# A change to a kernel

A Trainium2 kernel in Tile. Each change is traced through the code before it is run; then its result is given, and at the end why.

## The inputs

From the reference program:

~~~python
kernel_name = 'mk_pixart_resid_d2_seqx_r4_76b3ec'
~~~

The reference program's inputs, by name, type and shape:

~~~text
x: float32 [1, 2048, 256]
ctx_1024: float32 [1, 1601, 256]
condB_tau: float32 [1]
fside_BxS2_0: float32 [1, 1601]
condB_pt: float32 [1]
_lenS2: int32 [1]
L0_xcond_Wq: float32 [256, 256]
L0_xcond_bq: float32 [256]
L0_xcond_Wk: float32 [256, 256]
L0_xcond_bk: float32 [256]
L0_xcond_Wv: float32 [256, 256]
L0_xcond_bv: float32 [256]
L0_xcond_Wo: float32 [256, 256]
L0_xcond_bo: float32 [256]
L0_ffn_router_w: float32 [8, 256]
L0_ffn_router_b: float32 [8]
L0_ffn_expert_w: float32 [8, 256, 256]
L0_ffn_expert_b: float32 [8, 256]
L1_xcond_W_a: float32 [256, 256]
L1_xcond_W_c: float32 [256, 512]
L1_ffn_slot_init: float32 [64, 256]
L1_ffn_w1: float32 [512, 128]
L1_ffn_b1: float32 [128]
L1_ffn_w2: float32 [128, 64]
L1_ffn_b2: float32 [64]
L1_ffn_tau: float32 [1]
L1_ffn_Wih: float32 [768, 256]
L1_ffn_Whh: float32 [768, 256]
L1_ffn_bih: float32 [768]
L1_ffn_bhh: float32 [768]
L1_ffn_wq: float32 [256, 64]
L1_ffn_bq: float32 [64]
L1_ffn_wk: float32 [256, 64]
L1_ffn_bk: float32 [64]
L1_ffn_wv: float32 [256, 256]
L1_ffn_bv: float32 [256]
L1_ffn_ln_g: float32 [256]
L1_ffn_ln_b: float32 [256]
L1_ffn_wvp: float32 [256, 256]
L1_ffn_bvp: float32 [256]
L1_ffn_wo: float32 [256, 256]
L1_ffn_bo: float32 [256]
~~~

## The kernel

This version passes the check below. Parts that the changes do not touch are left out, as marked.

~~~python
from contextlib import ExitStack
import numpy as np
import concourse.bass as bass
import concourse.tile as tile
from concourse import mybir
from concourse.masks import make_identity
from concourse._compat import with_exitstack
F32 = mybir.dt.float32
F32R = mybir.dt.float32r
BF16 = mybir.dt.bfloat16
I32 = mybir.dt.int32
AF = mybir.ActivationFunctionType
ALU = mybir.AluOpType
AX = mybir.AxisListType
PSUM = bass.MemoryType.PSUM
P = 128
T = 2048
D = 256
S = 1601
NT = T // P
LB = 512
NLB = T // LB
TPB = LB // P
NS = (S + P - 1) // P
H = 16
E = D // H
HP = 32
NG = 4
NE = 8
NSLOT = 64
NW = 64
NK = NW + 1
EPS = 1e-5
HR, W = 64, 3
ROW_OFF, ROW_SHIFT = W * E, W * E + 2
NROW = 3 * E + 4
VW = E + 1
SP = 1608
# ... lines 39 to 44 stand in the diff
def body(ctx: ExitStack, tc: tile.TileContext, a: dict, out: bass.AP):
    nc = tc.nc
    keep = ctx.enter_context(tc.tile_pool(name="keep", bufs=1))
    work = [ctx.enter_context(tc.tile_pool(name="work", bufs=1))]
    x_sb = keep.tile([P, NT, D], F32, name="x_sb")
    def load(pool, name, cols, engine=None, rows=P, **kw):
        src = a[name]
        n = src.shape[0] // rows
        t = pool.tile([rows, n, cols], F32, name=name + "_sb", **kw)
        (engine or nc.sync).dma_start(t, src.rearrange("(c p) n -> p c n", p=rows))
        return t
    def load_rows(pool, name, rows=P, engine=None):
        t = pool.tile([rows, a[name].shape[0]], F32, name=name + "_b")
        (engine or nc.gpsimd).dma_start(t, a[name].partition_broadcast(rows))
        return t
    ident = keep.tile([P, P], F32, name="ident")
    make_identity(nc, ident)
    mhalf = keep.tile([P, 4], F32, name="mhalf")
    nc.gpsimd.memset(mhalf, -0.5)
    def layer_norm_stats(src, n, rows=P):
        stats = work[0].tile([P, 4, 6], F32, name="ln_stats")
        mv = work[0].tile([P, 4, 2], F32, name="ln_mv")
        for i in range(n):
            nc.vector.bn_stats(stats[:rows, i, :], src[:, i, :])
        for i in range(n):
            nc.vector.bn_aggr(mv[:rows, i, :], stats[:rows, i, :])
        ve = work[0].tile([P, 4], F32, name="ln_ve")
        nc.vector.tensor_scalar_add(ve[:rows, :n], mv[:rows, :n, 1], EPS)
        rstd = work[0].tile([P, 4], F32, name="ln_rstd")
        nc.gpsimd.tensor_tensor(rstd[:rows, :n], ve[:rows, :n], mhalf[:rows, :n], ALU.pow)
        return mv, rstd
    def layer_norm_apply(src, dst, i, stats, rows=P):
        mv, rstd = stats
        nc.vector.tensor_scalar(
            dst[:, i, :], src[:, i, :], mv[:rows, i, 0:1], rstd[:rows, i : i + 1],
            ALU.subtract, ALU.mult,
        )
    def layer_norm(src, dst, n, rows=P):
        stats = layer_norm_stats(src, n, rows)
        for i in range(n):
            layer_norm_apply(src, dst, i, stats, rows)
    def transpose_block(xn, dst, ps_pool, tag):
        for c in range(2):
            ps = ps_pool.tile([P, LB], F32, tag=tag, name="tr_ps")
            for t in range(TPB):
                nc.tensor.transpose(
                    ps[:, t * P : (t + 1) * P], xn[:, t, c * P : (c + 1) * P], ident
                )
            if c == 0:
                nc.vector.tensor_copy(dst[:, c, :], ps)
            else:
                nc.scalar.copy(dst[:, c, :], ps)
    xnT = keep.tile([P, 2, LB], F32, name="xnT")
    ew = keep.tile([P, 2, NE * D], F32, name="expert_wT_sb")
    rw = keep.tile([P, 2, NE], F32, name="router_wT_sb")
    rb = keep.tile([P, NE], F32, name="router_b_b")
    eb = keep.tile([NE, D], F32, name="eb")
    rev = keep.tile([P, 1, NE], F32, name="rev")
    gate_0 = keep.tile([P, TPB, NE], F32, name="gate_0")
    def load_experts():
        nc.sync.dma_start(ew, a["expert_wT"].rearrange("(c p) n -> p c n", p=P))
        nc.sync.dma_start(rw, a["router_wT"].rearrange("(c p) n -> p c n", p=P))
        nc.sync.dma_start(rb, a["router_b"].partition_broadcast(P))
        nc.sync.dma_start(eb, a["expert_b"])
        rev_i = work[0].tile([P, 1, NE], I32, name="rev_i", bufs=1)
        nc.gpsimd.iota(rev_i, pattern=[[0, 1], [-1, NE]], base=NE, channel_multiplier=0)
        nc.vector.tensor_copy(rev, rev_i)
    def route(xT, ps, pool, gate):
        n = gate.shape[1]
        full = [P, n, NE]
        for t in range(n):
            for c in range(2):
                nc.tensor.matmul(
                    ps[:, t, :], xT[:, c, t * P : (t + 1) * P], rw[:, c, :],
                    start=c == 0, stop=c == 1,
                )
        lg = pool.tile([P, TPB, NE], F32, name="r_lg")[:, :n]
        nc.vector.tensor_tensor(lg, ps, rb.unsqueeze(1).to_broadcast(full), ALU.add)
        mx = pool.tile([P, TPB, 1], F32, name="r_mx")[:, :n]
        nc.vector.tensor_reduce(mx, lg, AX.X, ALU.max)
        d = pool.tile([P, TPB, NE], F32, name="r_d")[:, :n]
        nc.vector.tensor_tensor(d, lg, mx.to_broadcast(full), ALU.subtract)
        nc.scalar.activation(d, d, AF.Exp)
        yield
        w = pool.tile([P, TPB, 1], F32, name="r_w")[:, :n]
        nc.vector.tensor_reduce(w, d, AX.X, ALU.add)
        nc.vector.reciprocal(w, w)
        nc.vector.tensor_tensor(d, lg, mx.to_broadcast(full), ALU.is_equal)
        nc.vector.tensor_tensor(d, d, rev.to_broadcast(full), ALU.mult)
        at = pool.tile([P, TPB, 1], F32, name="r_at")[:, :n]
        nc.vector.tensor_reduce(at, d, AX.X, ALU.max)
        nc.vector.tensor_tensor(gate, d, at.to_broadcast(full), ALU.is_equal)
        nc.vector.tensor_tensor(gate, gate, w.to_broadcast(full), ALU.mult)
        yield
    with (
# ... lines 140 to 146 stand in the diff
        kt = [kt_all[:, g] for g in range(NG)]
        v = att.tile([P, NS, H * VW + HP - VW + 1], F32, name="v")
        nq = 3
        qt = [att.tile([P, 2, LB], F32R, name=f"qt{n}") for n in range(nq)]
        ql = [att.tile([P, 2, LB], F32R, name=f"ql{n}") for n in range(nq)]
        hi_lo = [att.tile([P, LB], F32R, name=f"q{w}") for w in ("hi", "lo")]
        kb_all = att.tile([P, NG, 2, SP], BF16, name="kb")
        kb = [kb_all[:, g] for g in range(NG)]
        qb = [att.tile([P, 2, LB], BF16, name=f"qb{n}") for n in range(2)]
        one_two = [att.tile([P, LB], BF16, name=f"qp{w}") for w in range(2)]
        xn = att.tile([P, TPB, D], F32, name="xn")
        def raw(t):
            return t.bitcast(F32) if t.dtype == F32R else t
        k_rows = [dram.tile([P * W, SP], BF16, name=f"k_rows{n}") for n in range(2)]
        q_rows = [
            [
                [dram.tile([P * W, LB], t, name=f"q_rows{b}{n}{t == BF16:d}") for n in range(2)]
                for b in range(2)
            ]
            for t in (F32, BF16)
        ]
        def store_rows(rows, at, t, span=slice(None)):
            dst = rows.rearrange("(p w) s -> p w s", w=W)[:, at, span]
            src = raw(t)[:, span].unsqueeze(1)
            nc.sync.dma_start(dst, src.to_broadcast([P, dst.shape[1], dst.shape[2]]))
        def head_rows(rows, g, h):
            n = 2 * E * W
            at = h * HR * W + (g % 2) * n
            return rows[at : at + n, :].rearrange("(l r) s -> r l s", l=2)
        def fetch_rows(dst, rows, g):
            for h in range(2):
# ... lines 178 to 210 stand in the diff
                nc.vector.tensor_reduce(
                    neg, self.mx.rearrange("p a t c h -> p a t h c"), AX.X, ALU.max,
                    negate=True,
                )
                view = neg.rearrange("p a t h -> p t a h")
                nc.vector.tensor_copy(nsp[:, :, :, :, 0].bitcast(F32R), view)
                nc.vector.tensor_tensor(
                    nsp[:, :, :, :, 1], view, nsp[:, :, :, :, 0], ALU.subtract
                )
            def turned(self):
                q = qt[self.u % nq]
                ps = small()
                nT = att.tile([8, LB], F32, name="nT")
                for t in range(TPB):
                    nc.tensor.transpose(
                        ps[:8, t * P : (t + 1) * P],
                        self.nsp[:, t].rearrange("p a h w -> p (a h w)"), ident,
                    )
                nc.scalar.copy(nT, ps[:8, :])
                for pl in range(2):
                    for h in range(2):
                        r = h * HR + ROW_SHIFT
                        nc.sync.dma_start(
                            raw(q[r : r + 2, pl, :]),
                            nT[(pl * 2 + h) * 2 : (pl * 2 + h) * 2 + 2, :],
                        )
        def first_part(hi, ps, bias):
            nc.scalar.activation(hi, ps, AF.Identity, bias=bias)
        def second_part(lo, hi, ps, bias):
            nc.vector.scalar_tensor_tensor(lo, ps, bias, raw(hi), ALU.add, ALU.subtract)
# ... lines 241 to 247 stand in the diff
            cols = att.tile([P, 7], F32, name="cols")
            d = proj.tile([P, DP], F32, name="d")
            def load_ctx(engine, half, c):
                s0, sn = half * 2 * CH, (2 * CH, S - 2 * CH)[half]
                engine.dma_start(ctxT[:, c, s0 : s0 + sn], ctxT_in[:, c, s0 : s0 + sn])
            def load_x(engine, lb):
                ts = slice(lb * TPB, (lb + 1) * TPB)
                engine.dma_start(x_sb[:, ts, :], x_in[:, ts, :])
            nc.scalar.dma_start(cols, a["cols"])
            wk = load(proj, "WkT_h", D)
            load_ctx(nc.scalar, 0, 1)
            load_ctx(nc.sync, 0, 0)
            load_x(nc.scalar, 0)
            nc.sync.dma_start(d, a["delta"])
            load_ctx(nc.sync, 1, 0)
            load_ctx(nc.scalar, 1, 1)
            wq = load(att, "WqT_h", D, nc.scalar)
            wv = load(proj, "WvT", D)
            bk, bq, bv = cols[:, 0:2], cols[:, 2:4], cols[:, 4:6]
            nc.gpsimd.memset(ctxT[:, :, S:], 0.0)
            nc.gpsimd.memset(qb[1], 1.0)
            for n in range(nq):
                nc.gpsimd.memset(raw(qt[n]), 1.0)
                nc.gpsimd.memset(raw(ql[n]), 0.0)
            tau4 = proj.tile([P, 1], F32, name="tau4")
            nc.vector.tensor_scalar_mul(tau4, cols[:, 6:7], 0.25)
            nc.vector.tensor_scalar_mul(bk, bk, tau4)
            nc.vector.tensor_scalar_mul(wk, wk, tau4)
            pick = x_sb[:, 3 * TPB : 3 * TPB + 2, :].rearrange("p t d -> p (t d)")
            pick = pick.bitcast(BF16).rearrange("p (k l r) -> p k l r", k=4, l=2)
            nc.vector.memset(pick, 0.0)
            picked = pick.rearrange("p k l (h r) -> p k l h r", h=2)
            from_ident = ident.rearrange("p (h r) -> p h r", h=2)
            for k, ws in enumerate(((0, 1), (2,), (0, 2), (1,))):
                for w in ws:
                    for pl in range(2):
                        nc.vector.tensor_copy(
                            picked[:, k, pl, :, w : W * E : W],
                            from_ident[:, :, pl * E : (pl + 1) * E],
                        )
            pick_off = proj.tile([2, P], BF16, name="pick_off")
            nc.vector.memset(pick_off, 0.0)
            at_off = slice(ROW_OFF, ROW_OFF + 2)
            nc.vector.tensor_copy(
                pick_off.rearrange("p (h r) -> p h r", h=2)[:, :, at_off],
                ident[:2, :2].unsqueeze(1).to_broadcast([2, 2, 2]),
            )
            units = x_sb[:, 3 * TPB + 2, :]
            less_f = proj.tile([P, P], F32R, name="less_f")
            less_b = units[:, 0 : P // 2].bitcast(BF16)
            more_b = units[:, P // 2 : P].bitcast(BF16)
            nc.vector.tensor_scalar_mul(less_f, ident, -1.0)
# ... lines 300 to 302 left out
            nc.vector.tensor_reduce(ones, from_ident[:, :, at_off], AX.XY, ALU.add)
# ... lines 304 to 318 left out
            def fetch_offsets(rows, dst, g0, g1):
                n = rows.shape[0]
                for h in range(2):
                    r = h * HR + ROW_OFF
                    nc.sync.dma_start(
                        raw(dst[r : r + n, g0:g1]).rearrange("r g l s -> r (g l) s"),
                        rows[:, :SP].unsqueeze(1).to_broadcast([n, 2 * (g1 - g0), SP]),
# ... lines 326 to 332 left out
            def keys(n, half, part, ps):
                s0 = (half * 2 + part) * CH
                for c in range(2):
                    nc.tensor.matmul(
                        ps[:, part, :CH], wk[:, c, n * P : (n + 1) * P],
                        ctxT[:, c, s0 : s0 + CH], start=c == 0, stop=c == 1,
                    )
            def pieces(t, half):
                return t[:, half * 2 * CH : (half + 1) * 2 * CH].rearrange(
                    "p (k s) -> p k s", k=2
                )
            def first_keys(n, half, ps, hi):
                first_part(pieces(hi, half), ps[:, :, :CH], bk[:, n : n + 1])
            def second_keys(n, half, ps, hi, lo):
                second_part(
                    pieces(lo, half), pieces(hi, half), ps[:, :, :CH], bk[:, n : n + 1]
                )
            def store_search_keys(n, span=slice(None)):
                store_rows(k_rows[n], slice(0, 2), k1, span)
                store_rows(k_rows[n], slice(2, 3), k2, span)
            def fetch_search_keys(g):
                fetch_rows(kb[g], k_rows[g // 2], g)
            def spread(g):
                hi, lo = khi_of[g // 2], klo_of[g // 2]
                for w, t in ((1, hi), (2, hi), (0, lo)):
                    for h in range(2):
                        for pl in range(2):
                            f = h * HR + (2 * (g % 2) + pl) * E
                            nc.sync.dma_start(
                                raw(kt[g][h * HR + w : h * HR + W * E : W, pl, :]),
# ... lines 363 to 376 left out
            def block(lb):
                xb = x_sb[:, lb * TPB : (lb + 1) * TPB, :]
                rstd_of = []
                def stats():
                    rstd_of.append(layer_norm_stats(xb, TPB))
# ... lines 382 to 387 left out
                for c in range(2):
                    def turned(c=c):
                        ps = small()
# ... lines 391 to 393 left out
                    yield turned
                for n in range(2):
                    def project(n=n):
                        ps = small()
# ... lines 398 to 414 left out
            def store_queries(lb, n):
                search, rows = q_rows[1][lb % 2][n], q_rows[0][lb % 2][n]
                store_rows(search, slice(0, W, 2), one_two[0])
                store_rows(search, slice(1, 2), one_two[1])
                store_rows(rows, slice(0, 2), hi_lo[0])
                store_rows(rows, slice(2, 3), hi_lo[1])
            def take(ps, weights, part, stop=True):
                nc.tensor.matmul(
                    ps, weights, part, start=False, stop=stop, skip_group_check=True
                )
            def all_parts(ps, b):
                for t in (one_two, hi_lo):
                    first_part(t[0], ps, b)
                take(ps, less_b, one_two[0])
                first_part(one_two[1], ps, b)
                take(ps, more_b, one_two[0], False)
                take(ps, less_f, hi_lo[0])
# ... lines 432 to 434 left out
            def single():
                turns.append(0)
                if len(turns) % 2:
                    return ps_x.tile([P, LB], F32, tag="px", name="x_ps")
                return small()
            def pick_piece(c, pl):
                ps = single()[:, :CH]
                s0 = c * CH
                for k, t in enumerate((k1, k2)):
                    nc.tensor.matmul(
                        ps, pick[:, k, pl, :], t[:, s0 : s0 + CH], start=k == 0, stop=False
                    )
                nc.tensor.matmul(ps, pick_off, off_r[:, s0 : s0 + CH], start=False, stop=True)
                nc.scalar.copy(kb[0][:, pl, s0 : s0 + CH], ps)
            def pick_keys(half, pl, scalar):
                ps = big()
                for part in range(2):
                    s0 = (half * 2 + part) * CH
                    for k, t in enumerate((k1, k2)):
                        nc.tensor.matmul(
                            ps[:, part, :CH], pick[:, k, pl, :], t[:, s0 : s0 + CH],
                            start=k == 0, stop=False,
                        )
                    nc.tensor.matmul(
                        ps[:, part, :CH], pick_off, off_r[:, s0 : s0 + CH],
                        start=False, stop=True,
                    )
                dst = pieces(kb[0][:, pl, :], half)
                if scalar:
                    nc.scalar.copy(dst, ps[:, :, :CH])
                else:
                    nc.vector.tensor_copy(dst, ps[:, :, :CH])
            kept_q = []
            def pick_queries(ps, b):
                first_part(one_two[0], ps, b)
                second_part(one_two[1], one_two[0], ps, b)
                kept_q.append((ps, b))
                pick_keys(1, 0, True)
                to = big()
                for pl in range(2):
                    for k in range(2):
                        nc.tensor.matmul(
                            to[:, pl, :], pick[:, 2 + k, pl, :], one_two[k],
                            start=k == 0, stop=k == 1,
                        )
                nc.scalar.activation(qb[0][:, 0, :], to[:, 0, :], AF.Identity, bias=ones)
                nc.vector.tensor_scalar_add(qb[0][:, 1, :], to[:, 1, :], ones)
# ... lines 482 to 484 left out
            def fill_search(u):
                lb, g = divmod(u, NG)
                fetch_rows(qb[u % 2], q_rows[1][lb % 2][g // 2], g)
            def fill(u):
                lb, g = divmod(u, NG)
                rows = q_rows[0][lb % 2][g // 2]
                fetch_rows(qt[u % nq], rows, g)
                for h in range(2):
                    src = head_rows(rows, g, h).rearrange("(e w) l s -> e w l s", w=W)
                    nc.sync.dma_start(
                        raw(ql[u % nq][h * HR : h * HR + W * E : W]), src[:, W - 1]
                    )
            first = list(block(0))
            spare = [ps_x.tile([P, LB], F32, tag="px", name="busy_ps")]
            on = [qb[1]]
            def busy(n):
                src = on[0][:, 0, :LB]
                for _ in range(n):
# ... lines 503 to 507 left out
            ps_of = [two() for _ in range(2)]
# ... lines 509 to 529 left out
            def rest_of_first():
                first_part(hi_lo[0], *kept_q[0])
                first_keys(0, 1, ps_of[1], khi)
                take(kept_q[0][0], less_f, hi_lo[0])
                first_part(hi_lo[1], *kept_q[0])
                store_queries(0, 0)
            def seconds_of_first():
                for part in range(2):
                    s0 = (2 + part) * CH
                    take(ps_of[1][:, part, :CH], less_f, khi[:, s0 : s0 + CH])
                first_keys(0, 1, ps_of[1], klo)
                spread(0)
            def fetch_first():
                fill(0)
                fetch_offsets(off_rows[0], kt_all, 0, 1)
                fetch_offsets(off_rows[1], kb_all, 1, NG)
                fill_search(1)
                fetch_search_keys(1)
                fill(1)
                spread(1)
                fetch_offsets(off_rows[0], kt_all, 1, NG)
            rest = [
                rest_of_first,
                seconds_of_first,
                *(lambda c=c: pick_piece(c, 1) for c in range(4)),
                fetch_first,
                first[6],
            ]
            kept_k = {}
            def other_keys(c):
                ps = kept_k[c] = single()[:, :CH]
                s0 = c * CH
                for k in range(2):
                    nc.tensor.matmul(
                        ps, wk[:, k, P : 2 * P], ctxT[:, k, s0 : s0 + CH],
                        start=k == 0, stop=k == 1,
                    )
                at, b = slice(s0, s0 + CH), bk[:, 1:2]
                for hi in (k1, khi_of[1]):
                    first_part(hi[:, at], ps, b)
            def other_parts(c):
                ps, b, at = kept_k[c], bk[:, 1:2], slice(c * CH, (c + 1) * CH)
                second_part(klo_of[1][:, at], khi_of[1][:, at], ps, b)
                take(ps, less_b, k1[:, at])
                first_part(k2[:, at], ps, b)
            for c in range(4):
                rest += [lambda c=c: other_keys(c), lambda c=c: other_parts(c)]
            def spread_others():
                fill_search(2)
                fill(2)
                for g in (2, 3):
                    spread(g)
                    fetch_search_keys(g)
# ... lines 583 to 599 stand in the diff
        with (
# ... lines 601 to 607 stand in the diff
            nc.sync.dma_start(bo, a["bo"].partition_broadcast(P))
            load_x(nc.sync, 1)
            spread_others()
            def bias():
                bvr = att2.tile([P, 2, P], F32, tag="osb", name="bvr")
                for c in range(2):
                    nc.vector.tensor_copy(bvr[:, c, :], bv[:, c : c + 1].to_broadcast([P, P]))
                ps = small()
                for c in range(2):
                    nc.tensor.matmul(
                        ps[:, :D], bvr[:, c, :], wo[:, c, :], start=c == 0, stop=c == 1
                    )
                nc.vector.tensor_tensor(bo, bo, ps[:, :D], ALU.add)
                residual(0)
# ... lines 622 to 650 stand in the diff
                lb, g = divmod(u, NG)
                osb = att2.tile([P, TPB, P], F32, name="osb")
                nc.scalar.copy(osb.rearrange("p t q -> p (t q)"), acc)
                if g == 0:
                    nat_of[lb] = att2.tile([P, TPB, D], F32, name="nat", bufs=1)
                nat = nat_of[lb]
                def rows():
                    ps = small()
                    for t in range(TPB):
                        turn(ps, osb, t, 0)
                    ps = ps.rearrange("p (t j r) -> p t j r", t=TPB, r=HP)
                    rec = att2.tile([P, TPB, NG, 1], F32, name="rec")
                    nc.vector.reciprocal(rec, ps[:, :, :, E : E + 1])
                    nc.vector.tensor_tensor(
                        nat[:, :, g * NG * E : (g + 1) * NG * E].rearrange(
                            "p t (j r) -> p t j r", r=E
                        ),
                        ps[:, :, :, 0:E], rec.to_broadcast([P, TPB, NG, E]), ALU.mult,
                    )
                yield rows
                if g < NG - 1:
                    return
                aT = att2.tile([P, 2, LB], F32, name="aT", bufs=1)
                for c in range(2):
                    def turned(c=c):
                        ps = small()
                        for t in range(TPB):
                            turn(ps, nat, t, c)
                        nc.scalar.copy(aT[:, c, :], ps)
                    yield turned
                for half in range(2):
                    def out_half(half=half):
                        ps = small().rearrange("p (t d) -> p t d", t=2)
                        for tt in range(2):
                            t = half * 2 + tt
                            for c in range(2):
                                nc.tensor.matmul(
                                    ps[:, tt, :], aT[:, c, t * P : (t + 1) * P], wo[:, c, :],
                                    start=c == 0, stop=c == 1,
                                )
                        xs = x_sb[:, lb * TPB + half * 2 : lb * TPB + half * 2 + 2, :]
                        nc.vector.tensor_tensor(xs, xs, ps, ALU.add)
                    yield out_half
            def block_0():
                steps = list(block(0))[:5]
                routed = []
                def begin():
                    ps = small()[:, : TPB * NE].rearrange("p (t e) -> p t e", e=NE)
                    routed.append(route(xnT, ps, att2, gate_0))
                    next(routed[0])
                return steps + [begin, lambda: next(routed[0])]
            def weigh(u, i, acc, es):
                n = srows(i)
                for j in range(NG):
                    h = (u % NG) * NG + j
                    nc.tensor.matmul(
                        acc[HP * j : HP * (j + 1), :], v[:n, i, h * VW : h * VW + HP],
                        es[j // 2][:n, j % 2, :], start=i == 0, stop=i == NS - 1,
                    )
                if i == NS - 1:
                    later.extend(finish(u, acc))
            blocks_at = {(0, 8): 1, (NG, 2): 2, (2 * NG, 2): 3}
            before = None
            for u in range(NU):
                acc = None
                for i in range(NS):
                    if (u, i) == (0, 4):
                        later.insert(0, bias)
                    if (u, i) == (0, 1):
                        for lb in range(2, NLB):
                            load_x(nc.sync, lb)
                    if (u, i) == (2, 0):
                        load_experts()
                    if (u, i) == (NU - 3, 2):
                        later.extend(block_0())
                    if (u, i) in blocks_at:
                        lb = blocks_at[u, i]
                        later.extend(block(lb))
                        later.append(lambda lb=lb: residual(lb))
                    if u and i == 6 and u + nq - 1 < NU:
                        assert u % NG != 2 or len(later) < 2, (u, len(later))
                        fill(u + nq - 1)
                        fill_search(u + nq - 1)
                    n = srows(i)
                    es = []
                    assert i or len(begun) >= u, (u, begun)
                    ready = bool(later)
                    for pl in range(2):
                        slot = (u * NS + i) * 2 + pl
                        look(slot)
                        ps = two()
                        for k, q in enumerate((qt, ql)):
                            for h in range(2):
                                rows = slice(h * HR, h * HR + NROW)
                                nc.tensor.matmul(
                                    ps[:n, h, :], kt[u % NG][rows, pl, i * P : i * P + n],
                                    q[u % nq][rows, pl, :], start=k == 0, stop=k == 1,
                                )
# ... lines 749 to 762 stand in the diff
                        acc = ps_o.tile([P, LB], F32, tag="po", name="acc")
                    before = (u, i, acc, es)
            weigh(*before)
            while later:
                later.pop(0)()
    late = ctx.enter_context(tc.tile_pool(name="late", bufs=1))
    moe = ctx.enter_context(tc.tile_pool(name="moe", bufs=2))
    work[0] = ctx.enter_context(tc.tile_pool(name="work4", bufs=8))
    slot = ctx.enter_context(tc.tile_pool(name="slot", bufs=1))
    y_pool = ctx.enter_context(tc.tile_pool(name="ps_y", bufs=4, space=PSUM))
    ps_pool = ctx.enter_context(tc.tile_pool(name="ps", bufs=3, space=PSUM))
    si_pool = ctx.enter_context(tc.tile_pool(name="ps_si", bufs=1, space=PSUM))
    ctx.enter_context(tc.manual_schedule())
    def bank(shape, name):
        n = int(np.prod(shape[1:]))
        ps = ps_pool.tile([P, LB], F32, tag="ps", name=name)[: shape[0], :n]
        if len(shape) == 3:
            ps = ps.rearrange("p (a b) -> p a b", a=shape[1])
        return ps
    ctx_sb = late.tile([P, NS, D], F32, name="ctx_sb")
    nfull = S // P
    nc.sync.dma_start(
        ctx_sb[:, :nfull, :], a["ctx"][: nfull * P, :].rearrange("(i p) d -> p i d", p=P)
    )
    nc.sync.dma_start(ctx_sb[: S - nfull * P, nfull, :], a["ctx"][nfull * P :, :])
    wa = load(late, "W_aT", D)
    wc = load(late, "W_cT", D)
    sT = load(late, "slotT", NSLOT)
    w1 = load(late, "w1", D // 2)
    w2 = load(late, "w2", NSLOT)
    whh = load(late, "WhhT", 3 * D)
    wih = load(late, "WihT", 3 * D)
    wsq = load(late, "wq", D // 4)
    wsk = load(late, "wk", D // 4)
    wsv = load(late, "wv", D)
    wvpT = load(late, "wvpT", D)
    wout = load(late, "wo", D)
    slen_i = late.tile([P, 1], I32, name="slen_i")
    nc.gpsimd.dma_start(slen_i, a["slen"].partition_broadcast(P))
    pt = load_rows(late, "pt")
    b1 = late.tile([P, 1], F32, name="b1")
    nc.gpsimd.dma_start(b1, a["b1"])
    b2 = load_rows(late, "b2")
    rtau = load_rows(late, "rtau")
    s_nat = late.tile([NSLOT, D], F32, name="s_nat")
    nc.gpsimd.dma_start(s_nat, a["slot"])
    bih = load_rows(late, "bih", NSLOT)
    bhh = load_rows(late, "bhh", NSLOT)
    bsq = late.tile([NSLOT, 1], F32, name="bsq")
    nc.gpsimd.dma_start(bsq, a["bsq"])
    bsk = late.tile([NSLOT, 1], F32, name="bsk")
# ... lines 814 to 818 left out
    BLOCKS = [(0, TPB), (TPB, TPB), (2 * TPB, TPB), (3 * TPB, 2), (3 * TPB + 2, 2)]
    calm = []
    def busy(n):
        for _ in range(n if calm else 0):
# ... lines 823 to 826 left out
    def of_block(lb):
        t0, nt = BLOCKS[lb]
        return x_sb[:, t0 : t0 + nt, :], nt
    def normed(lb, xn, xT):
        xb, nt = of_block(lb)
        stats = []
        for t in range(0, nt, 2):
            stats.append(layer_norm_stats(xb[:, t : t + 2], 2))
# ... lines 835 to 850 left out
    def turned_gate(lb):
        gate, nt = gate_of[lb], BLOCKS[lb][1]
        ps = bank([NE, nt * P], "g_ps")
        for t in range(nt):
            nc.tensor.transpose(ps[:, t * P : (t + 1) * P], gate[:, t, :], ident)
        gT = moe.tile([NE, LB], F32, name="gT")
        nc.scalar.copy(gT[:, : nt * P], ps)
        return gT
    def front(lb):
        xn = moe.tile([P, TPB, D], F32, name="xn2")
        xT = moe.tile([P, 2, LB], F32, name="xT2")
# ... lines 862 to 864 left out
        ps = bank([P, nt, NE], "r_ps")
        gate_of[lb] = moe.tile([P, TPB, NE], F32, name="r_gate")[:, :nt]
        yield from route(xT, ps, moe, gate_of[lb])
    def experts(lb):
# ... lines 869 to 871 left out
        for t in range(nt):
            tok = slice(t * P, (t + 1) * P)
# ... lines 874 to 890 left out
            if t % 2:
                ps = y_pool.tile([P, 2, D], F32, tag="y", name="eb_ps")
                for k in range(2):
                    tok = slice((t - 1 + k) * P, (t + k) * P)
# ... lines 895 to 898 left out
    def window():
        for _ in range(5):
# ... lines 901 to 909 left out
        nc.vector.tensor_scalar(base, base, float(S - NW), None, ALU.min)
# ... lines 911 to 916 left out
        at = late.tile([NW, 1], F32, name="at")
        nc.vector.tensor_copy(at, at_i)
        nc.vector.tensor_tensor(at, at, base[:NW, :], ALU.add)
        nc.vector.tensor_copy(at_i, at)
# ... lines 921 to 950 left out
        nc.vector.tensor_reduce(nout, inr, AX.X, ALU.add)
        nc.vector.tensor_scalar(nout, nout, -1.0, float(S - 1), ALU.mult, ALU.add)
        row_i = late.tile([P, NS], I32, name="row_i")
        nc.gpsimd.iota(row_i, pattern=[[P, NS]], base=0, channel_multiplier=1)
        row = late.tile([P, NS], F32, name="row")
# ... lines 956 to 961 left out
        one = late.tile([1, 1], F32, name="one")
        nc.gpsimd.memset(one, 1.0)
        for _ in range(4):
# ... lines 965 to 967 left out
        ps = bank([P, 2, NW], "eT_ps")
# ... lines 969 to 974 left out
        ps = bank([1, D], "out_ps")
# ... lines 976 to 983 left out
        ps = bank([P, 2], "oT_ps")
# ... lines 985 to 991 left out
        ps = bank([P, 2, NW], "m_ps")
# ... lines 993 to 998 left out
        nc.vector.tensor_tensor(
            m[:, :, :NW], ps, inr.unsqueeze(1).to_broadcast([P, 2, NW]), ALU.mult
        )
        yield
        ps = bank([NK, D], "ew_ps")
# ... lines 1004 to 1009 left out
    def windowed(lb):
# ... lines 1011 to 1013 left out
        xT = moe.tile([P, 2, LB], F32, name="xT3")
        yield from normed(lb, xn, xT)
        m, neg, nout, evw = ready["window"]
        ps = bank(full, "s3_ps")
# ... lines 1018 to 1025 left out
        mx = moe.tile([P, TPB, 1], F32, name="mx3")[:, :nt]
        nc.vector.tensor_reduce(mx, sc, AX.X, ALU.max)
        nc.vector.tensor_tensor(sc, sc, mx.to_broadcast(full), ALU.subtract)
# ... lines 1029 to 1031 left out
        nc.vector.tensor_reduce(sm, sc, AX.X, ALU.add)
# ... lines 1033 to 1037 left out
        ps = bank([NK, nt * P], "t3_ps")
        for t in range(nt):
            nc.tensor.transpose(ps[:, t * P : (t + 1) * P], sc[:, t, :], ident)
        scT = moe.tile([NK, LB], F32, name="scT")
        nc.scalar.copy(scT[:, : nt * P], ps)
        yield
        for half in range(nt // 2):
            ps = bank([P, 2, D], "o3_ps")
            for tt in range(2):
                tok = slice((half * 2 + tt) * P, (half * 2 + tt + 1) * P)
# ... lines 1048 to 1058 left out
    xn4 = slot.tile([P, NT, D + 1], F32, name="xn4")
    nc.gpsimd.memset(xn4[:, :, D : D + 1], 1.0)
    aT = slot.tile([P, T], F32R, name="aT4")
    psi = si_pool.tile([NSLOT, D + 1], F32, name="si_ps")
    hidden = {}
    def slots():
        smT = slot.tile([P, 2, 1], F32, name="smT")
        nc.vector.tensor_reduce(smT, sT, AX.X, ALU.add)
# ... lines 1067 to 1071 left out
        ps = bank([P, 1], "b1_ps")
# ... lines 1073 to 1076 left out
        brz = slot.tile([NSLOT, 2 * D], F32, name="brz")
        nc.vector.tensor_tensor(brz, bih[:, 0 : 2 * D], bhh[:, 0 : 2 * D], ALU.add)
        ps = bank([NSLOT, 2 * D], "rz_ps")
# ... lines 1080 to 1085 left out
        hn = slot.tile([NSLOT, D], F32, name="hn")
        ps = bank([NSLOT, D], "hn_ps")
# ... lines 1088 to 1094 left out
        ps = bank([P, 2, D], "w2_ps")
# ... lines 1096 to 1103 left out
        ps = bank([1, D], "b2_ps")
# ... lines 1105 to 1107 left out
        bboth = slot.tile([1, D], F32, name="bboth")
        nc.vector.tensor_copy(bboth, ps)
        ones = slot.tile([1, P], F32, name="ones4")
# ... lines 1111 to 1115 left out
    def weights(lb):
        t0, nt = BLOCKS[lb]
        full = [P, nt, NSLOT]
        xb = xn4[:, t0 : t0 + nt, 0:D]
        xT = moe.tile([P, 2, LB], F32, name="xT4")
        yield from normed(lb, xb, xT)
        xs = x_sb[:, t0 : t0 + nt, :]
        nc.gpsimd.tensor_tensor(
            xs, xs, bso.unsqueeze(1).to_broadcast([P, nt, D]), ALU.add
        )
        ps = bank([P, nt * P], "h_ps")
        for c in range(2):
            nc.tensor.matmul(ps, w1[:, c, :], xT[:, c, : nt * P], start=c == 0, stop=c == 1)
        hT = moe.tile([P, LB], F32, name="hT")
# ... lines 1130 to 1132 left out
        ps = bank(full, "l_ps")
# ... lines 1134 to 1138 left out
        nc.vector.tensor_tensor(lg, ps, b2.unsqueeze(1).to_broadcast(full), ALU.add)
# ... lines 1140 to 1142 left out
        rest = moe.tile([P, TPB, NSLOT], F32, name="rest")[:, :nt]
        for t in range(nt):
            nc.vector.max(mx8[:, t, :], lg[:, t, :])
            nc.vector.match_replace(rest[:, t, :], mx8[:, t, :], lg[:, t, :], -3e38)
        busy(4)
        yield
        nc.vector.tensor_tensor(rest, rest, lg, ALU.not_equal)
# ... lines 1150 to 1153 left out
        nc.vector.tensor_tensor(lg, lg, rest, ALU.mult)
        sm = moe.tile([P, TPB, 1], F32, name="sm4")[:, :nt]
        nc.vector.tensor_reduce(sm, lg, AX.X, ALU.add)
# ... lines 1157 to 1159 left out
        nc.vector.tensor_tensor(
            alpha, lg.unsqueeze(2).to_broadcast(two_of),
            sm.unsqueeze(2).to_broadcast(two_of), ALU.mult,
# ... lines 1163 to 1165 left out
        for t in range(nt):
            nc.tensor.matmul(
                psi, alpha[:, t, 0, :], xn4[:, t0 + t, :],
                start=t0 + t == 0, stop=t0 + t == NT - 1,
            )
        ps = bank([P, nt * P], "at_ps")
        for t in range(nt):
            nc.tensor.transpose(ps[:, t * P : (t + 1) * P], alpha[:, t].rearrange("p k s -> p (k s)"), ident)
        at = aT[:, t0 * P : (t0 + nt) * P]
        nc.scalar.copy(at, ps)
        yield
        nc.vector.tensor_tensor(
            at[NSLOT:], ps[NSLOT:], at[NSLOT:].bitcast(F32), ALU.subtract
# ... lines 1179 to 1181 left out
        rows = [r for r in rows if r is not None]
# ... lines 1183 to 1193 left out
    def aside(n):
        done = []
        while beside and len(done) < n:
            row = beside.pop(0)
            if next(row, beside) is not beside:
                done.append(row)
        beside.extend(done)
    for lb in range(NB):
        ahead = front(lb + 1) if lb + 1 < NB else iter(())
        beside.insert(0, ahead)
        for n, _ in enumerate(experts(lb)):
# ... lines 1205 to 1207 left out
        for _ in ahead:
            pass
        if lb == 0:
            beside.append(slots())
        beside.append(after(windowed(lb), weights(lb)))
    calm.append(y_pool.tile([P, 2, D], F32, tag="y", name="busy_ps"))
# ... lines 1214 to 1216 left out
    den = slot.tile([NSLOT, 1], F32, name="den")
    nc.vector.tensor_scalar_add(den, psi[:, D : D + 1], 1e-8)
    nc.vector.reciprocal(den, den)
    si = slot.tile([NSLOT, D], F32, tag="si", name="si")
    nc.vector.tensor_scalar_mul(si, psi[:, 0:D], den)
    def turned(src, name, times=1):
        ps = bank([P, 2, NSLOT], name + "_ps")
# ... lines 1224 to 1227 left out
        if times == 1:
            t = slot.tile([P, 2, NSLOT], F32, name=name)
            nc.vector.tensor_copy(t, ps)
        else:
            t = slot.tile([P, 2, times, NSLOT], F32, name=name)
            nc.vector.tensor_copy(
                t, ps.unsqueeze(2).to_broadcast([P, 2, times, NSLOT])
            )
        return t
    siT = turned(si, "siT")
# ... lines 1238 to 1240 left out
    for ps, span in ((psz, slice(0, 2 * D)), (psn, slice(2 * D, 3 * D))):
# ... lines 1242 to 1249 left out
    bn = slot.tile([NSLOT, D], F32, tag="si", name="bn")
# ... lines 1251 to 1254 left out
    sn = slot.tile([NSLOT, D], F32, name="sn")
# ... lines 1256 to 1258 left out
    snT = turned(sn, "snT")
    qk = []
    for wt, b, name in ((wsq, bsq, "q4"), (wsk, bsk, "k4")):
        ps = bank([NSLOT, NSLOT], name + "_ps")
        for c in range(2):
            nc.tensor.matmul(ps, wt[:, c, :], snT[:, c, :], start=c == 0, stop=c == 1)
        t = slot.tile([NSLOT, NSLOT], F32, name=name)
        nc.vector.tensor_scalar_add(t, ps, b)
        qk.append(t)
# ... lines 1268 to 1270 left out
    v4 = slot.tile([NSLOT, D], F32, name="v4")
    nc.vector.tensor_tensor(v4, psv, bsv, ALU.add)
    ps = bank([NSLOT, NSLOT], "qk_ps")
    nc.tensor.matmul(ps, qk[0], qk[1], start=True, stop=True)
    busy(5)
    nmx = slot.tile([NSLOT, 1], F32, name="nmx4")
    nc.vector.tensor_reduce(nmx, ps, AX.X, ALU.max, negate=True)
    scale = float((D // 4) ** -0.5)
    nc.vector.tensor_scalar_mul(nmx, nmx, scale)
    pa = slot.tile([NSLOT, NSLOT], F32, name="pa4")
    ssum = slot.tile([NSLOT, 1], F32, name="ssum")
    nc.scalar.activation(pa, ps, AF.Exp, bias=nmx, scale=scale, accum_out=ssum)
    nc.vector.reciprocal(ssum, ssum)
    nc.vector.tensor_scalar_mul(pa, pa, ssum)
    ps = bank([NSLOT, NSLOT], "pt_ps")
    nc.tensor.transpose(ps, pa, ident[:NSLOT, :NSLOT])
    paT = slot.tile([NSLOT, NSLOT], F32, name="paT")
    nc.vector.tensor_copy(paT, ps)
    ps = bank([NSLOT, D], "sc_ps")
    nc.tensor.matmul(ps, paT, v4, start=True, stop=True)
    busy(9)
    y = slot.tile([NSLOT, 1, D], F32, name="y4")
    nc.vector.tensor_tensor(y[:, 0, :], sn, ps, ALU.add)
    layer_norm(y, y, 1, rows=NSLOT)
    both, bboth, ones = hidden["both"]
    yT = turned(y[:, 0, :], "yT", 2)
    ps = bank([P, D], "s2_ps")
    nc.tensor.matmul(ps, ones, bboth, start=True, stop=False)
# ... lines 1299 to 1303 left out
    parts = [slot.tile([P, D], F32R, name=f"s2_{k}") for k in range(2)]
# ... lines 1305 to 1307 left out
    for t2 in range(NT // 2):
        ps = bank([P, 2, D], "f_ps")
# ... lines 1310 to 1316 left out
        o = moe.tile([P, 2, D], F32, name="o", bufs=3)
        tl = slice(t2 * 2, t2 * 2 + 2)
        nc.vector.tensor_tensor(o, x_sb[:, tl, :], ps, ALU.add)
        nc.sync.dma_start(o_out[:, tl, :], o)
def lay_out(i):
# ... lines 1322 to 1326 left out
    delta[:S] = i["fside_BxS2_0"][0]
# ... lines 1328 to 1333 left out
    got = {
# ... lines 1335 to 1352 left out
        "slot": i[f + "slot_init"],
# ... lines 1354 to 1390 left out
~~~

## The check

Each version is built for the chip and then run in the instruction-level simulator with its race detector on. The run must end, and the outputs must be finite and agree with the reference within bounds. A version can fail by a data race, a semaphore race, a deadlock, NaN or inf, wrong values, a read of memory that it has not written, or a refusal by the build. The simulator fills memory that was never written with NaN and refuses most reads of bytes that still belong to an earlier tile. Tile gives a tile its slot at its first write; tiles of one tag take their slots in the order in which the code first writes them, while other ready work may be reordered; a deadlock over slots is found when the kernel is built.

## Change 1, to the kernel above

~~~diff
--- before.py
+++ after.py
@@ -39,6 +39,10 @@
 CH = SP // 4
 DP = 13
 PADDED = -3e38
+NFULL = TPB * 2 * (S // LB)
+NBP = NFULL + 2
+NB_UNIT = 2 * NBP
+REST = S - S // LB * LB
 def srows(i):
     return min(P, S - i * P)
 @with_exitstack
@@ -140,7 +144,6 @@
         tc.tile_pool(name="att", bufs=1) as att,
         tc.tile_pool(name="dram", bufs=1, space=bass.MemoryType.DRAM) as dram,
         tc.tile_pool(name="ps_s", bufs=2, space=PSUM) as ps_s,
-        tc.tile_pool(name="ps_a", bufs=1, space=PSUM) as ps_a,
         tc.manual_schedule(),
     ):
         kt_all = att.tile([P, NG, 2, SP], F32R, name="kt")
@@ -178,33 +181,55 @@
                 nc.sync.dma_start(
                     raw(dst[h * HR : h * HR + W * E]), head_rows(rows, g, h)
                 )
+        pools = []
         def two():
             return ps_s.tile([P, 2, LB], F32, tag="psc", name="s_ps")
         def small():
-            return ps_a.tile([P, LB], F32, tag="pa1", name="a1_ps")
+            return pools[-1].tile([P, LB], F32, tag="pa1", name="a1_ps")
         def big():
-            return ps_a.tile([P, 2, LB], F32, tag="pa2", name="a2_ps")
+            return pools[-1].tile([P, 2, LB], F32, tag="pa2", name="a2_ps")
         def turn(ps, src, t, c, n=P):
             nc.tensor.transpose(ps[:, t * P : (t + 1) * P], src[:, t, c * P : c * P + n], ident)
         class Search:
             def __init__(self, u):
                 self.u, self.n = u, 0
                 self.mx = att.tile([P, 2, TPB, 4, 2], F32, name="mx", bufs=2)
+            def product(self, ps, pl, t, h, s0, n):
+                u, g = self.u, self.u % NG
+                rows = slice(h * HR, h * HR + ROW_SHIFT)
+                nc.tensor.matmul(
+                    ps, qb[u % 2][rows, pl, t * P : (t + 1) * P],
+                    kb[g][rows, pl, s0 : s0 + n], start=True, stop=True,
+                )
             def take(self, ps, m):
-                u, g = self.u, self.u % NG
-                n, self.n = self.n, min(self.n + m, 64)
-                for k in range(self.n - n):
-                    h, c = (n + k) % 2, (n + k) // 2 % 4
-                    t, pl = (n + k) // 8 % 4, (n + k) // 32
-                    rows = slice(h * HR, h * HR + ROW_SHIFT)
-                    nc.tensor.matmul(
-                        ps[:, k, :CH], qb[u % 2][rows, pl, t * P : (t + 1) * P],
-                        kb[g][rows, pl, c * CH : (c + 1) * CH], start=True, stop=True,
+                pl, i = divmod(self.n, NBP)
+                m = min(m, (NBP if i >= NFULL else NFULL) - i)
+                self.n += m
+                mx = self.mx[:, pl]
+                if i >= NFULL:
+                    of = ps[:, :m, : 4 * REST].rearrange("p m (t h s) -> p m t h s", t=2, h=2)
+                    t0 = (i - NFULL) * 2
+                    for k in range(m):
+                        for t in range(2):
+                            for h in range(2):
+                                self.product(of[:, k, t, h], pl, t0 + 2 * k + t, h, 3 * LB, REST)
+                    out = mx[:, t0 : t0 + 2 * m, 3, :]
+                    nc.vector.tensor_reduce(
+                        out, ps[:, :m, : 4 * REST].rearrange("p m (x s) -> p m x s", s=REST)
+                        if m > 1 else of[:, 0], AX.X, ALU.max,
                     )
-                flat = self.mx.rearrange("p a t c h -> p (a t c h)")
+                    return m
+                at = []
+                for k in range(m):
+                    t, c, h = (i + k) // 6, (i + k) // 2 % 3, (i + k) % 2
+                    at.append((t * 4 + c) * 2 + h)
+                    self.product(ps[:, k], pl, t, h, c * LB, LB)
+                flat = mx.rearrange("p t c h -> p (t c h)")
+                step = at[-1] - at[0] if m > 1 else 1
                 nc.vector.tensor_reduce(
-                    flat[:, n : self.n], ps[:, : self.n - n, :CH], AX.X, ALU.max
-                )
+                    flat[:, at[0] : at[-1] + 1 : step], ps[:, :m], AX.X, ALU.max
+                )
+                return m
             def least(self):
                 neg = att.tile([P, 2, TPB, 2], F32, name="neg", bufs=2)
                 nsp = self.nsp = att.tile([P, TPB, 2, 2, 2], F32, name="nsp", bufs=2)
@@ -241,7 +266,9 @@
         with (
             tc.tile_pool(name="proj", bufs=1) as proj,
             tc.tile_pool(name="ps_x", bufs=1, space=PSUM) as ps_x,
+            tc.tile_pool(name="ps_a", bufs=1, space=PSUM) as ps_a,
         ):
+            pools.append(ps_a)
             ctxT = proj.tile([P, 2, SP], F32, name="ctxT")
             ctxT_in = a["ctxT"].rearrange("(c p) s -> p c s", p=P)
             x_in = a["x"].rearrange("(t p) d -> p t d", p=P)
@@ -583,17 +610,18 @@
             rest.append(lambda: store_search_keys(1))
             rest += [lambda i=i: values(i) for i in range(NS)]
             search = Search(0)
-            for n in range(34):
-                if n < 32:
+            for n in range(28):
+                if n < 26:
                     search.take(two() if n % 2 else big(), 2)
                 else:
-                    (search.least, search.turned)[n - 32]()
-                if rest:
-                    rest.pop(0)()
-                if n % 2 and (2 < n < 18 or n == 31):
+                    (search.least, search.turned)[n - 26]()
+                for _ in range(2 if n % 4 == 3 and n > 10 else 1):
+                    if rest:
+                        rest.pop(0)()
+                if n % 2 and (2 < n < 18 or n == 25):
                     spare[0], on[0] = two()[:, 0, :], kb[0]
                     busy(5)
-                if n > 30:
+                if n > 24:
                     busy(4)
             for step in rest:
                 step()
@@ -601,7 +629,9 @@
             tc.tile_pool(name="att2", bufs=2) as att2,
             tc.tile_pool(name="esp", bufs=5) as esp,
             tc.tile_pool(name="ps_o", bufs=1, space=PSUM) as ps_o,
+            tc.tile_pool(name="ps_b", bufs=3, space=PSUM) as ps_b,
         ):
+            pools.append(ps_b)
             nat_of = {}
             wo = load(att2, "WoT", D, bufs=1)
             bo = att2.tile([P, D], F32, name="bo", bufs=1)
@@ -622,29 +652,27 @@
             NU = NLB * NG
             LEAD, NSL, LATE = 8, 2 * NS, 9
             searches, held, begun = [], [], []
-            taken, last, at, busy_to = 0, 1, 0, 0
-            def look(x):
-                nonlocal taken, last, at, busy_to
+            taken, at = 0, 0
+            def look(x, n=1):
+                nonlocal taken, at
                 at += 1
-                if held and held[0][0] + 3 < at and at >= busy_to:
+                if held and held[0][0] + 3 < at:
                     search = held.pop(0)[1]
                     search.turned()
                     begun.append(search.u)
-                    busy_to = at + 2
                     return
-                if taken >= min(64 * (NU - 1), 64 * (x + LEAD) / NSL):
-                    return
-                if not searches:
-                    searches.append(Search(taken // 64 + 1))
-                search = searches[0]
-                last = 2 if last == 1 or at < busy_to else 1
-                before = search.n
-                search.take(big() if last == 2 else small().unsqueeze(1), last)
-                taken += search.n - before
-                if search.n == 64:
-                    search.least()
-                    searches.pop()
-                    held.append((at, search))
+                for _ in range(n):
+                    if taken >= min(NB_UNIT * (NU - 1), NB_UNIT * (x + LEAD) / NSL):
+                        return
+                    if not searches:
+                        searches.append(Search(taken // NB_UNIT + 1))
+                    search = searches[0]
+                    taken += search.take(small().unsqueeze(1), 1)
+                    if search.n == NB_UNIT:
+                        search.least()
+                        searches.pop()
+                        held.append((at, search))
+                        return
             later, free = [], 0
             nat_of = {}
             def finish(u, acc):
@@ -749,14 +777,13 @@
                         e = esp.tile([P, 2, LB], F32, name="es")
                         nc.scalar.activation(e[:n], ps[:n], AF.Exp)
                         es.append(e)
-                    look(slot + 0.5)
+                    look(slot + 0.5, 2)
                     if before is not None:
                         weigh(*before)
                         look(slot)
                     if ready and slot >= free:
                         rest_of_it = later.pop(0)()
                         free = slot + (2 if len(later) > LATE or rest_of_it else 4)
-                        busy_to = at + (9 if rest_of_it else 2)
                         if rest_of_it:
                             later.insert(0, rest_of_it)
                     if i == 0:
~~~

### Trace

1. Hunks in order.
 - Constants: NFULL = 4\*2\*3 = 24, NBP = 26, NB_UNIT = 52, REST = 1601 - 1536 = 65.
 - The outer `ps_a` pool goes. `small()` and `big()` now take tiles from `pools[-1]`.
 - `Search.take` is rewritten: 512-column products, one per bank, plus packed remainder banks holding four 65-column products each. New helper `product`; `mx` is written in a new order.
 - `ps_a` reopens beside `proj`.
 - The first search loop runs 28 trips with extra pops from `rest`.
 - `ps_b` (bufs=3) opens beside `ps_o`.
 - `look` takes a count, `busy_to` goes, and the middle call asks for 2.

2. PSUM space. First phase: `ps_s` 2\*2 = 4 banks, `ps_x` 1, `ps_a` pa1 1 + pa2 2, so 8. Second phase: 4 + `ps_o` 1 + `ps_b` 3\*1 = 8. A `big()` call in the second phase would add six banks. The printed callers of `big()` are `pick_keys`, `pick_queries` and the first search loop, all inside the `proj` block, and `look` now calls only `small()`. The total fits exactly.

3. Full products, `two()`/`big()` form, m = 2.
 - Call 0: i = 0, t = 0, c = 0, h = 0,1, `at` = [0, 1], step 1.
 - Call 5: i = 10, t = 1, c = 2, `at` = [12, 13].
 - Call 11: i = 22, t = 3, c = 2, `at` = [28, 29].
 - i stays even, so c never changes inside a pair.
 - The output slice has 2 elements and the input is [P, 2, 512].
 - Each 512-column fp32 result is 2048 bytes, exactly one bank, and h = 0 and h = 1 go to different banks.

4. Coverage. Per plane, 12 calls of full products and one remainder call make 13, so 26 calls finish 52. Trips 26 and 27 index `(search.least, search.turned)[0]` and `[1]`. Columns c = 0..2 of `mx` come from the full products and c = 3 from the remainder. Is any `mx` byte read unwritten by `least`? At m = 1, i = 24 gives t0 = 0 and i = 25 gives t0 = 2, two t each. At m = 2, t0 = 0 covers t 0..3. All 32 values of each plane are written.

5. Key columns: 3\*512 + 65 = 1601, inside SP = 1608. The seven padding columns are no longer read, which leaves the maximum over real keys. Plane 1 of `kb[0]` is first read at trip 13; the four `pick_piece(c, 1)` steps are popped at trips 2 to 5. Plane 0 was already needed whole by trip 3 of the old loop, and none of the steps popped before that writes it.

6. Remainder reduce shape. At m = 2 the input is [P, 2, 4, 65], giving eight results in order k, t, h. The output is `mx[:, 0:4, 3, :]`, [P, 4, 2], eight elements in order t, h. The element order agrees although the two shapes differ. Would the builder compare shapes? Elsewhere `tensor_reduce` takes both a kept-1 output (`mx` in `route`) and a dropped axis (`neg`), so an exact shape rule is not evident. The Trainium skill does not say. This remains a small risk. The m = 1 case is [P, 2, 2] on both sides.

7. Remainder matmuls. `for t in range(2): for h in range(2): self.product(of[:, k, t, h], pl, ...)`. For k = 0 the four outputs start at columns 0, 65, 130 and 195 of one bank, 260 columns in all. Each uses `start=True, stop=True`, so the bit clears hurt no open sum. The operand rows are `slice(h * HR, h * HR + ROW_SHIFT)`: partitions 0..49 for h = 0 and 64..113 for h = 1. These are disjoint row groups of the array. Both write all 128 output partitions, hence every quadrant of the same bank.

8. What orders h = 0 against h = 1? Both are TensorE instructions with no wait between them. The Trainium skill's PSUM page says different row tiles may not access one PSUM bank at the same time. It says software must synchronise them, and that such pairs measured a collision at 4 or more fp32 columns. Here each writes 65. Its tensor-engine page says matmuls in different row groups run concurrently, starting about 4 ns apart, while completing in order; completion order does not keep their writes apart. Tile gives two TensorE instructions queue order only, which does not cover row tiles.

9. Did the old code already do this? Old `take` wrote `ps[:, k, :CH]` with h = (n + k) % 2, so at m = 2 the two row groups had separate banks, and at m = 1 a tile held one product. The score matmuls write `ps[:n, h, :]`, again a bank per h. `weigh` shares a bank among column groups only, with K = 128 or 65 rows from partition 0. The packed remainder is the only printed place where h = 0 and h = 1 share a bank. First occurrence: call 12 of the first search, i = 24, on a `big()` tile, in both k banks.

10. Second-phase pacing. Per i there are looks of 1 + 1 + 2 + 1 = 5 products at most; 4 are needed on average. In unit 0 there is no `weigh` at i = 0, so 4 products are done after i = 0, 49 after i = 9, and 52 at i = 10. `turned` comes on the fourth later look, at i = 11, before the `begun` assertion of unit 1. Search 2 may start only when 2\*(x + 8) > 52, x = 18.5; `fill_search(2)` ran in `spread_others`. Later units fill at i = 6, x = 12, before their search begins. `busy_to` never gated `later.pop`, so the `len(later) < 2` assertion keeps its pacing.

11. `rest` pops. The printed entries are 8 + 8 + 1 + 13 = 30, and trips 0..25 pop 26 + 4 (trips 11, 15, 19, 23) = 30. Lines between the printed entries are left out, so this is exact only for what is shown. With that count the spare tile taken at trip 25 sees no later `two()` allocation from `rest`, and its `busy(4)` calls are on a live tile. No slot cycle shows.

12. Weighing. Arithmetic, coverage, bank totals and search pacing hold. The reduce with [2, 4] against [4, 2] is a lesser build risk. The standing fault is step 8: adjacent matmuls from row groups 0 and 64 writing one bank with nothing between them, on every remainder tile of every search. The values would likely be right in an in-order model, so a pass is possible if the detector ignores row tiles. The forecast is a PSUM bank conflict, reported as a race.

Verdict before the run: it fails with a data race (chance of passing: 42 in 100).

### Result

The version failed with a data race.

~~~text
PsumBankConflict: PSUM bank conflict (core 0): PE WRITE(a2_ps_476) and the earlier PE WRITE(a2_ps_476) both use PSUM bank 6, partitions 0-31, and nothing orders them: the earlier instruction is PE instruction #240 and engine PE is only synchronized with PE instructions through #224. PSUM collision: two Tensor Engine matmuls from different row tiles (stationary operands at SBUF partitions 0 and 64, tiling mode 64x128) write the same PSUM bank quadrant (partitions 0-127 and 0-127) without ordering. The PE array runs different row tiles of one tiling mode concurrently; on trn2 this is NRT error 1004 (PSUM_COLLISION) at 4 or more fp32 columns per matmul and silently wrong sums at 1-2 columns.
Prior Instruction I-477 :  PE Matmult out=[dt.float32@a2_ps_476_set:[[1024, 128], [1, 65]]] in=[dt.bfloat16@kb_96_set+1536:[[12864, 50], [1, 65]], dt.bfloat16@qb0_97_set:[[1024, 50], [1, 128]]] start_tensor_calc=True stop_tensor_calc=True tile_size=(64, 128) tile_position=(0, 0) ldweights=False 
Current Instruction I-478 :  PE Matmult out=[dt.float32@a2_ps_476_set+65:[[1024, 128], [1, 65]]] in=[dt.bfloat16@kb_96_set+824832:[[12864, 50], [1, 65]], dt.bfloat16@qb0_97_set+65536:[[1024, 50], [1, 128]]] start_tensor_calc=True stop_tensor_calc=True tile_size=(64, 128) tile_position=(64, 0) ldweights=False 
~~~

## Trying a fix

Step 8 found this fault: I-477 (row tile 0) and I-478 (row tile 64) write columns 0 and 65 of `a2_ps_476`, bank 6, unordered. Each bank must hold one `h`; packing all four `t` of one `h` keeps tile sizes and counts.

~~~diff
--- before.py
+++ after.py
@@ -208,15 +208,11 @@
                 mx = self.mx[:, pl]
                 if i >= NFULL:
-                    of = ps[:, :m, : 4 * REST].rearrange("p m (t h s) -> p m t h s", t=2, h=2)
-                    t0 = (i - NFULL) * 2
+                    of = ps[:, :m, : 4 * REST].rearrange("p m (t s) -> p m t s", s=REST)
+                    h0 = i - NFULL
                     for k in range(m):
-                        for t in range(2):
-                            for h in range(2):
-                                self.product(of[:, k, t, h], pl, t0 + 2 * k + t, h, 3 * LB, REST)
-                    out = mx[:, t0 : t0 + 2 * m, 3, :]
-                    nc.vector.tensor_reduce(
-                        out, ps[:, :m, : 4 * REST].rearrange("p m (x s) -> p m x s", s=REST)
-                        if m > 1 else of[:, 0], AX.X, ALU.max,
-                    )
+                        for t in range(TPB):
+                            self.product(of[:, k, t], pl, t, h0 + k, 3 * LB, REST)
+                    out = mx[:, :, 3, h0 : h0 + m].rearrange("p t h -> p h t")
+                    nc.vector.tensor_reduce(out, of, AX.X, ALU.max)
                     return m
                 at = []
~~~

Bank `k` now takes only products of `h0 + k`, so its four writers share a row tile and queue order suffices. Items 24 and 25 still fill all eight `c` = 3 values of a plane, and the reduce has [P, m, 4] on both sides. The bank total stays 8. The remaining risk is a hidden fault in the second phase, such as a slot cycle when a `small()` tile is held across several `look` calls; this weighs modestly. Chance of passing: 85 in 100.

The patched version passed the check.

The pass confirms the cause: with `of[:, k, t]` taking head `h0 + k`, a bank holds one row tile, and all 32 values of a plane are still written. It was not run on a chip. The patch cures the fault and keeps the change's tile sizes and counts; what it gives up is neighbouring matmuls of different row groups within a remainder bank. No slot cycle showed, and no other printed place needs mending.

## Why change 1 failed

The deciding rule is in the Trainium skill's PSUM page: different row tiles may not access one bank at the same time, and software must order them. Tile leaves two TensorE accesses to one bank in queue order, which is not enough across row tiles. Before the change, `ps[:, k, :CH]` gave each h its own bank. A chip would be harmed: error 1004 is measured at 4 or more fp32 columns, and these matmuls write 65.

The trace in hindsight. The forecast was right. Step 8 decided it, with step 7 supplying the row groups and step 9 naming the first pair: call 12, i = 24, a `big()` tile, as the message shows.

A small slip stands in step 10: "x = 18.5". The bound 2\*(x + 8) > 52 means x > 18, and the values tried at i = 9 are 18, 19, 19.5 and 19, so the first to meet it is 19. The pacing conclusion is unaffected.

Step 6's doubt, [2, 4] against [4, 2], rested on no known rule. The run got past the build, so that shape was likely accepted; the patched version has matching shapes anyway. Step 11 is false where it says that lines between the printed entries of `rest` are left out: the code from `rest = [` to the line that appends `values(i)` is printed whole, so its count of 30 is exact. Step 12's "values would likely be right" was not tested.

To carry over. When small matmul outputs are packed into one PSUM bank, list the start partition of each one's operands: if they fall in different row tiles of one tiling mode and cover the same quadrant, queue order on TensorE does not keep their writes apart, so give each row tile its own bank, or have a wait or an explicit drain order the writes.
